# A change to a kernel

A Trainium2 kernel in Tile. Each change is traced through the code before it is run; then its result is given, and at the end why.

## The inputs

From the reference program:

~~~python
kernel_name = 'mk_flamingo_gated_d4_seqx_r8_1a2d3a'
~~~

The reference program's inputs, by name, type and shape:

~~~text
x: float32 [128, 64, 128]
ctx_768: float32 [128, 64, 96]
mask_BxS2_bk0: bool [128, 64]
mask_BxS2_bf1: bool [128, 64]
g_xattn: float32 [4]
g_ffn: float32 [4]
L0_xattn_W_q: float32 [128, 512]
L0_xattn_W_k: float32 [96, 512]
L0_xattn_W_v: float32 [96, 512]
L0_xattn_W_o: float32 [512, 128]
L0_xattn_b_o: float32 [128]
L0_ffn_sim_matrix: float32 [128, 16]
L0_ffn_gates: float32 [16]
L0_ffn_q_proj: float32 [16, 128, 64]
L0_ffn_k_proj: float32 [16, 128, 64]
L0_ffn_v_proj: float32 [16, 128, 64]
L0_ffn_o_proj: float32 [16, 64, 128]
L1_xattn_Wq: float32 [128, 512]
L1_xattn_Wk: float32 [96, 512]
L1_xattn_Wv: float32 [96, 512]
L1_xattn_Wo: float32 [512, 128]
L1_xattn_bo: float32 [128]
L1_ffn_w_freq_real: float32 [128, 128]
L1_ffn_w_freq_imag: float32 [128, 128]
L1_ffn_bias: float32 [128]
L2_xattn_Wq: float32 [128, 128]
L2_xattn_bq: float32 [128]
L2_xattn_Wk: float32 [96, 128]
L2_xattn_bk: float32 [128]
L2_xattn_Wv: float32 [96, 128]
L2_xattn_bv: float32 [128]
L2_xattn_Wo: float32 [128, 128]
L2_xattn_bo: float32 [128]
L2_ffn_gate_w: float32 [32, 128]
L2_ffn_gate_bias: float32 [32]
L2_ffn_expert_gate: float32 [32, 64, 128]
L2_ffn_expert_up: float32 [32, 64, 128]
L2_ffn_expert_down: float32 [32, 128, 64]
L2_ffn_shared_gate: float32 [128, 128]
L2_ffn_shared_up: float32 [128, 128]
L2_ffn_shared_down: float32 [128, 128]
L3_xattn_g_norm: float32 [128]
L3_xattn_null_kv: float32 [2, 64]
L3_xattn_Wq: float32 [128, 1024]
L3_xattn_Wkv: float32 [96, 2048]
L3_xattn_Wout: float32 [1024, 128]
L3_xattn_g_out: float32 [128]
L3_ffn_U1: float32 [128, 32]
L3_ffn_V1: float32 [32, 512]
L3_ffn_b1: float32 [512]
L3_ffn_U2: float32 [512, 32]
L3_ffn_V2: float32 [32, 128]
L3_ffn_b2: float32 [128]
~~~

## The kernel

This version passes the check below. Parts that the changes do not touch are left out, as marked.

~~~python
from contextlib import ExitStack
import numpy as np
import concourse.bass as bass
import concourse.tile as tile
from concourse import bass_utils, mybir
from concourse._compat import with_exitstack
F32 = mybir.dt.float32
U8 = mybir.dt.uint8
U32 = mybir.dt.uint32
AF = mybir.ActivationFunctionType
ALU = mybir.AluOpType
AX = mybir.AxisListType
P = 128
NB, SQ, DM = 128, 64, 128
DC = 96
NTOK = NB * SQ
NT = NTOK // P
NP = NT // 2
NG = NT // 4
FMAX = float(np.finfo(np.float32).max)
EPS = 1e-5
class Cols:
    def __init__(self, **widths):
        self.at, n = {}, 0
        for k, w in widths.items():
            self.at[k] = (n, n + w)
            n += w
        self.n = n
# ... lines 29 to 38 stand in the diff
    "cst": Cols(ident=128, ones=128, iota=16, tri=16, causal=128),
    "row": Cols(gx=4, gf=4, b0=128, b1=128, b1f=128, b2=128, b3f=128, gates=16, gb=32, nk=64, go=128),
}
@with_exitstack
def flamingo_kernel(ctx: ExitStack, tc: tile.TileContext, a: dict, out: bass.AP):
    nc = tc.nc
    vec, act, pool, pe = nc.vector, nc.scalar, nc.gpsimd, nc.tensor
    const = ctx.enter_context(tc.tile_pool(name="const", bufs=1))
    wpool = ctx.enter_context(tc.tile_pool(name="weights", bufs=1))
    psum = ctx.enter_context(tc.tile_pool(name="psum", bufs=1, space=bass.MemoryType.PSUM))
    def bank(name):
        return psum.tile([P, 512], F32, tag="one", name=name, bufs=4)
    def banks(name):
        return psum.tile([P, 2, 512], F32, tag="two", name=name, bufs=2)
    def views(t, key):
        return {k: t[:, lo:hi] for k, (lo, hi) in LAY[key].at.items()}
    def weights(key, queue=nc.sync):
        tag = "wx" if key.endswith("x") else "wf"
        t = wpool.tile([P, LAY[key].n], F32, tag=tag, name=f"w_{key}")
        queue.dma_start(out=t, in_=a[key])
        return views(t, key)
    def load(t, key, lo, hi, rows=slice(None)):
        nc.sync.dma_start(out=t, in_=a[key][rows, lo:hi])
    cst_t = const.tile([P, LAY["cst"].n], F32, name="cst_t")
    cst = views(cst_t, "cst")
    ident = cst["ident"]
# ... lines 65 to 67 left out
    ctxT = const.tile([DC + 1, NTOK], F32, name="ctxT")
    x_out = out.rearrange("b s c -> (b s) c").rearrange("(t p) c -> p t c", p=P)
    W = {}
# ... lines 71 to 91 left out
        for lo, hi in ((512, 1024), (1024, 2048)):
# ... lines 93 to 95 left out
        for lo, hi in ((2048, 4096), (4096, 8192)):
# ... lines 97 to 99 left out
    tg = const.tile([P, 8], F32, name="tg")
    act.activation(tg, row_t[:, 0:8], AF.Tanh)
    gbias = {}
    def gated_bias(key):
        if key not in gbias:
            n = dict(b0=0, b1=1, b1f=5, b2=2, b3f=7, go=3)[key]
            gbias[key] = const.tile([P, DM], F32, name=f"gbias_{key}")
            dve.tensor_scalar(gbias[key], row[key], tg[:, n:n + 1], None, ALU.mult)
        return gbias[key]
    nhalf = const.tile([P, 4], F32, name="nhalf")
    pool.memset(nhalf, -0.5)
    def bc(ap, axis, n):
        shape = list(ap.shape)
        shape.insert(axis, n)
        return ap.unsqueeze(axis).to_broadcast(shape)
# ... lines 115 to 128 left out
    dve, actor, gps, mat, sp = engines = [InOrder(e) for e in (vec, act, pool, pe, nc.sync)]
    def opened(name, bufs=1, side=None):
        pl = tc.tile_pool(name=name, bufs=bufs, side=side, reuse_waits="tile")
        return pl
    RIGHT = "right"
# ... lines 134 to 136 left out
        def step(self):
            if self.front:
                self.front = next(self.gen)
# ... lines 140 to 143 left out
        def __init__(self, engines, wk, late, w, off, p, name, qs, ks, mask=None, null=None, vrows=DC):
# ... lines 145 to 148 left out
        def new(self, tag, shape, bufs=1):
            return self.home.get(tag, self.wk).tile(shape, F32, tag=tag, name=f"{tag}_{self.name}", bufs=bufs)
# ... lines 151 to 205 left out
        def power(self):
            s16 = self.s.rearrange("p a r k -> p (a r) k")
            self.act.activation(s16, s16, AF.Exp)
        def divide(self):
            s16 = self.s.rearrange("p a r k -> p (a r) k")
            den, rec = self.new("den", [P, 16]), self.new("rec", [P, 16])
            self.dve.tensor_reduce(den, s16, AX.X, ALU.add)
            self.dve.reciprocal(rec, den)
            self.at = self.s if self.null is None else self.new("at", [P, 8, 2, 64])
            self.pool.tensor_tensor(self.at.rearrange("p a r k -> p (a r) k"), s16[:, :, 0:64], bc(rec, 2, 64), ALU.mult)
        def turn(self):
            self.aT = self.new("aT", [P, 2, 4, P])
            for t in range(2):
                ps = bank(f"psa_{self.name}_{t}")
                for j in range(4):
                    self.pe.transpose(ps[:, j * P:(j + 1) * P], self.at[:, t * 4 + j].rearrange("p r k -> p (r k)"), ident)
                self.act.copy(self.aT[:, t].rearrange("p j q -> p (j q)"), ps)
# ... lines 223 to 247 left out
        def new(self, tag, shape, bufs=1):
            return self.wk.tile(shape, F32, tag=tag, name=f"{tag}_{self.name}", bufs=bufs)
# ... lines 250 to 292 left out
    def cross(key, gate, bias, masked, nxt, ahead, start, mixed=False):
        yield False
        w = W[key]
        with opened(f"{key}_3") as late, opened(f"{key}_2") as wk, opened(f"{key}_1") as one:
# ... lines 297 to 302 left out
            N = [Norm(engines, wk, f"{key}_{p}") for p in range(NP)]
            xp = [x[:, 2 * p:2 * p + 2, :] for p in range(NP)]
            def norm(p, N=N, bias=bias, tag="ln_xn"):
                N[p].scaled(xp[p], tag)
                gps.tensor_tensor(xp[p], xp[p], bc(gated_bias(bias), 1, 2), ALU.add)
            def add(p):
                ps = bank(f"pso_{key}_{p}")
                H[p].project(ps)
                add_pair(p, ps, gate)
# ... lines 312 to 356 left out
    def l0_ffn(ahead):
        w = W["l0f"]
        XS = 5
        with opened("l0f_0", side=RIGHT) as fr:
# ... lines 361 to 366 left out
            dve.tensor_tensor(sq, w["sim"], w["sim"], ALU.mult)
# ... lines 368 to 377 left out
            dve.tensor_tensor(simn[:, 0:16], w["sim"], sr, ALU.mult)
            yield True
            st = [{} for _ in range(NG)]
            def small(g, tag, shape, dt=F32, bufs=1):
                st[g][tag] = wk.tile(shape, dt, tag=tag, name=f"{tag}_l0f_{g}", bufs=bufs)
                return st[g][tag]
# ... lines 384 to 386 left out
            def big(g, tag, bufs=1):
                st[g][tag] = homes[tag in FRONT].tile([P, 512], F32, tag=HOME.get(tag, tag), name=f"{tag}_l0f_{g}", bufs=bufs)
                return st[g][tag]
# ... lines 390 to 406 left out
            def norm(g):
                t0 = 4 * g
                xn = big(g, "xn").rearrange("p (t c) -> p t c", c=P)
                for t in range(4):
                    actor.activation(xn[:, t, :], x[:, t0 + t, :], AF.Identity, bias=st[g]["nb"][:, t:t + 1],
                                   scale=st[g]["rr"][:, t:t + 1])
            def transposes(g):
                xn = st[g]["xn"].rearrange("p (t c) -> p t c", c=P)
                ps = bank(f"psx_l0f_{g}")
                for t in range(4):
                    mat.transpose(ps[:, t * P:(t + 1) * P], xn[:, t, :], ident)
                actor.copy(big(g, "xT", 3), ps)
# ... lines 419 to 426 left out
            def router(g):
# ... lines 428 to 437 left out
                m8, ix = small(g, "m8", [P, 4, 8]), small(g, "ix", [P, 4, 8], U32)
# ... lines 439 to 457 left out
            def spread(g):
# ... lines 459 to 465 left out
            def fetch(g):
                wv = st[g]["wd"].rearrange("(j r) q -> r j q", r=2)
# ... lines 468 to 484 left out
            with opened("l0f_2") as wk2, opened("l0f_wb") as wbp:
# ... lines 486 to 488 left out
                def weigh(g, c, flip):
                    xs = wk2.tile([P, 2, 512], F32, tag="xs", name=f"xs_l0f_{g}_{c}_{flip}", bufs=XS)
                    dve.tensor_tensor(xs, st[g][f"wb{c}{flip}"], bc(st[g]["xT"], 1, 2), ALU.mult)
                    st[g][f"xs{c}{flip}"] = xs
                def qkv(g, c):
# ... lines 494 to 496 left out
                    xs = [[st[g][f"xs{c}{flip}"][:, i, :] for flip in range(2)] for i in range(2)]
# ... lines 498 to 502 left out
                    for i in range(2):
                        j = 2 * c + i
                        for flip in range(2):
                            mat.matmul(acc[flip * 64:(flip + 1) * 64, 1, :], lhsT=w[("va", "vb")[flip]][:, j * 64:(j + 1) * 64],
                                       rhs=xs[i][flip], start=j == 0, stop=j == 7)
                def leave(g):
                    acc = st[g]["qkv"]
                    actor.activation(big(g, "qT")[0:64, :], acc[0:64, 0, :], AF.Copy, scale=0.125)
                    actor.copy(big(g, "kT")[0:64, :], acc[64:128, 0, :])
                    actor.copy(big(g, "vT"), acc[:, 1, :])
                def scores(g):
                    S = st[g]
                    ps = S["pss"] = bank(f"pss_l0f_{g}")
                    for t in range(4):
                        cols = slice(t * P, (t + 1) * P)
# ... lines 518 to 526 stand in the diff
                    m, den = small(g, "m", [P, 4]), small(g, "den", [P, 4])
                    dve.tensor_reduce(m, s, AX.X, ALU.max)
                    dve.tensor_scalar(m, m, -1.0, None, ALU.mult)
                    at = big(g, "at")
                    for t in range(4):
                        actor.activation(at[:, t * P:(t + 1) * P], s[:, t, :], AF.Exp, bias=m[:, t:t + 1], accum_out=den[:, t:t + 1])
                def divide(g):
                    S = st[g]
                    rec = small(g, "rec", [P, 4])
                    dve.reciprocal(rec, S["den"])
                    for t in range(4):
                        cols = slice(t * P, (t + 1) * P)
                        actor.activation(S["at"][:, cols], S["at"][:, cols], AF.Copy, scale=rec[:, t:t + 1])
                def turn(g):
                    S = st[g]
                    ps = bank(f"psa_l0f_{g}")
                    for t in range(4):
                        mat.transpose(ps[:, t * P:(t + 1) * P], S["at"][:, t * P:(t + 1) * P], ident)
                    actor.copy(big(g, "aT"), ps)
                def heads(g):
                    S = st[g]
# ... lines 548 to 554 stand in the diff
                    dve.tensor_tensor(mix, st[g][f"wb{c}0"], bc(st[g]["oT"], 1, 2), ALU.mult)
                    st[g][f"mix{c}"] = mix
                def experts(g, c):
                    if c == 0:
                        st[g]["yo"] = bank(f"psy_l0f_{g}")
                    for i in range(2):
                        j = 2 * c + i
                        mat.matmul(st[g]["yo"], lhsT=w["o"][:, j * P:(j + 1) * P], rhs=st[g][f"mix{c}"][:, i, :],
                                  start=j == 0, stop=j == 7)
                def rows(g):
                    actor.copy(big(g, "ys"), st[g]["yo"])
                def back(g):
                    ys = st[g]["ys"]
                    ps = st[g]["psback"] = bank(f"psback_l0f_{g}")
                    for t in range(4):
                        mat.transpose(ps[:, t * P:(t + 1) * P], ys[:, t * P:(t + 1) * P], ident)
                def add(g):
                    xs = x[:, 4 * g:4 * g + 4, :].rearrange("p t c -> p (t c)")
                    dve.scalar_tensor_tensor(xs, st[g]["psback"], tg[:, 4:5], xs, ALU.mult, ALU.add)
                    st[g].clear()
                PLAN = [
# ... lines 576 to 579 left out
                    (0, qkv, 3), (-1, mixed, 0), (-1, mixed, 1), (0, leave), (-1, experts, 0), (-1, mixed, 2),
                    (-1, experts, 1), (-1, mixed, 3), (-1, experts, 2), (1, weigh, 0, 0), (1, weigh, 0, 1),
                    (-1, experts, 3), (-1, rows), (3, statistics), (3, norm),
                ]
                fetch(0)
                weigh(0, 0, 0)
                weigh(0, 0, 1)
                for i in range(NG + 2):
                    for n, (lag, f, *more) in enumerate(PLAN):
                        if 0 <= i + lag < NG:
                            f(i + lag, *more)
                        if i == n == 0:
                            router(1)
                            spread(1)
                            fetch(1)
                    if i == 1:
# ... lines 596 to 795 stand in the diff
        BIG = 3.0e38
        ahead().step()
        with opened("l2f_0", 2, RIGHT) as fr:
            homes = {True: fr}
            MAIN = ("ys",)
            st = [{} for _ in range(NG)]
            def new(g, tag, shape, dt=F32, bufs=2):
                st[g][tag] = homes[tag not in MAIN].tile(shape, dt, tag=tag, name=f"{tag}_l2f_{g}", bufs=bufs)
                return st[g][tag]
            def statistics(g):
                sts, mv = new(g, "sts", [P, 4, 6]), new(g, "mv", [P, 4, 2])
                for t in range(4):
                    dve.bn_stats(sts[:, t, :], x[:, 4 * g + t, :])
                for t in range(4):
                    dve.bn_aggr(mv[:, t, :], sts[:, t, :])
                rs, rr = new(g, "rs", [P, 4]), new(g, "rr", [P, 4])
                gps.tensor_scalar(rs, mv[:, :, 1], EPS, None, ALU.add)
                gps.tensor_tensor(rr, rs, nhalf, ALU.pow)
            def norm(g):
                xn = new(g, "xn", [P, 4, P], bufs=1)
                for t in range(4):
                    dve.tensor_scalar(xn[:, t, :], x[:, 4 * g + t, :], st[g]["mv"][:, t, 0:1], st[g]["rr"][:, t:t + 1],
                                      ALU.subtract, ALU.mult)
            def transposes(g):
                ps = bank(f"psx_l2f_{g}")
                for t in range(4):
                    mat.transpose(ps[:, t * P:(t + 1) * P], st[g]["xn"][:, t, :], ident)
                actor.copy(new(g, "xT", [P, 512]), ps)
            def logits(g):
                ps = st[g]["psl"] = bank(f"psl_l2f_{g}")
                for t in range(4):
                    mat.matmul(ps[32 * t:32 * t + 32, 0:P], lhsT=w["gw"], rhs=st[g]["xT"][:, t * P:(t + 1) * P],
                               start=True, stop=True)
                actor.copy(new(g, "lgT", [P, P], bufs=1), ps[:, 0:P])
            def sigmoid(g):
                mat.transpose(st[g]["psl"][:, P:2 * P], st[g]["lgT"], ident)
# ... lines 832 to 838 stand in the diff
                    dve.max(m8[:, i, :], c8[:, i, :])
# ... lines 840 to 846 stand in the diff
                dve.tensor_tensor(eq.rearrange("p t a b -> p t (a b)"), eq.rearrange("p t a b -> p t (a b)"),
                                  bc(cst["tri"], 1, 4), ALU.mult)
                dve.tensor_tensor(gt.rearrange("p t a b -> p (t a b)"), gt.rearrange("p t a b -> p (t a b)"),
                                  eq.rearrange("p t a b -> p (t a b)"), ALU.add)
                dve.tensor_reduce(rank, gt.rearrange("p t a b -> p (t a) b"), AX.X, ALU.add)
                dve.tensor_scalar(gm, rank, 2.0, None, ALU.is_lt)
            def best_experts(g):
                mk, b8, rp = st[g]["mk"], new(g, "b8", [P, 4, 8]), new(g, "rp", [P, 4, 32])
                dve.copy_predicated(mk.rearrange("p t (g e) -> p (t g) e", e=8), bc(st[g]["gm"], 2, 8),
                                    st[g]["ch"].rearrange("p t (g e) -> p (t g) e", e=8))
                for t in range(4):
                    dve.max(b8[:, t, :], mk[:, t, :])
# ... lines 859 to 863 left out
                dve.tensor_tensor(wt, rp, st[g]["sc"], ALU.mult)
# ... lines 865 to 869 left out
            def spread(g):
# ... lines 871 to 877 left out
            def fetch(g):
                wv = st[g]["wd"].rearrange("(j r) q -> r j q", r=2)
# ... lines 880 to 884 left out
            def hidden(g, j):
                xT = st[g]["xT"]
# ... lines 887 to 906 left out
            def leave(g):
                actor.copy(new(g, "ys", [P, 512]), st[g]["yo"])
            def rows(g):
# ... lines 910 to 912 left out
            def add(g):
                xs = x[:, 4 * g:4 * g + 4, :].rearrange("p t c -> p (t c)")
                dve.scalar_tensor_tensor(xs, st[g]["psback"], tg[:, 6:7], xs, ALU.mult, ALU.add)
                st[g].clear()
            PLAN = {
# ... lines 918 to 945 left out
    def l3_cross(ahead):
        w = W["l3x"]
        rs = (64 ** -0.5) ** 0.5
        one = ctx.enter_context(opened("l3x_0", side=RIGHT))
# ... lines 950 to 962 left out
        ps = bank("psnv")
# ... lines 964 to 970 left out
        N = [Norm(engines, one, f"l3x_{p}") for p in range(NP)]
# ... lines 972 to 1028 left out
    def l3_ffn(ahead):
        w = {}
        with opened("l3f_0", 2, RIGHT) as wk, ExitStack() as stack:
# ... lines 1032 to 1041 left out
                rs, rr = (wk.tile([P, 4], F32, tag=k, name=f"{k}_{nm}") for k in ("rs", "rr"))
# ... lines 1043 to 1048 left out
                xn = st[i]["xn", c] = wk.tile([P, 4, P], F32, tag="xn", name=f"xn_l3f_{g}")
# ... lines 1050 to 1054 left out
            def transposes(i, c):
                ps = bank(f"psx_l3f_{4 * i + c}")
                for t in range(4):
                    mat.transpose(ps[:, t * P:(t + 1) * P], st[i]["xn", c][:, t, :], ident)
                xT = st[i]["xT", c] = wk.tile([P, 512], F32, tag="xT", name=f"xT_l3f_{4 * i + c}", bufs=4)
                actor.copy(xT, ps)
# ... lines 1061 to 1084 left out
            def leave(i):
                st[i]["qT"] = wk2.tile([P, 512], F32, tag="qT", name=f"qT_l3f_{i}")
                actor.copy(st[i]["qT"], st[i]["psq"])
            def out_(i):
                for k in range(2):
                    pss = {c: bank(f"psy_l3f_{i}_{c}") for c in (2 * k, 2 * k + 1)}
                    for t in range(4):
                        cols = slice(t * P, (t + 1) * P)
                        for c in pss:
                            rows = slice(32 * c, 32 * c + 32)
                            mat.matmul(pss[c][:, cols], lhsT=st[i]["qT"][rows, cols], rhs=w["v2"][rows, :],
                                       start=True, stop=True)
                    for c in pss:
                        t0 = 16 * i + 4 * c
                        xs = x[:, t0:t0 + 4, :].rearrange("p t c -> p (t c)")
                        dve.scalar_tensor_tensor(xs, pss[c], tg[:, 7:8], xs, ALU.mult, ALU.add)
                        nc.sync.dma_start(out=x_out[:, t0:t0 + 4, :], in_=x[:, t0:t0 + 4, :])
            for n in range(-7, NG + 2):
                if n == -1:
                    w.update(W["l3f"])
                    wk2 = stack.enter_context(opened("l3f_2", 2))
# ... lines 1106 to 1123 left out
    def ahead(n):
        return lambda: layers[n + 1]
# ... lines 1126 to 1140 left out
    for k, (lo, hi) in LAY[key].at.items():
        m = _rows(np.asarray(parts[k], np.float32).reshape(-1, hi - lo))
        got.append(m)
    return np.ascontiguousarray(np.concatenate(got, axis=1))
# ... lines 1145 to 1148 left out
def _layout(i):
    f = {}
    f["x"] = i["x"].reshape(NT, P, DM).transpose(1, 0, 2).reshape(P, NT * DM)
    f["ctxT"] = np.concatenate([i["ctx_768"].reshape(NTOK, DC).T, np.ones((1, NTOK), np.float32)])
    for name, key in (("m0", "mask_BxS2_bk0"), ("m1", "mask_BxS2_bf1")):
        f[name] = i[key].reshape(NT, 2, SQ).transpose(1, 0, 2).reshape(2, NT * SQ)
    f["l0x"] = _pack("l0x", q=i["L0_xattn_W_q"], k=i["L0_xattn_W_k"], v=_v_cols(i["L0_xattn_W_v"]),
                     o=_o_rows(i["L0_xattn_W_o"]))
    f["l1x"] = _pack("l1x", q=i["L1_xattn_Wq"], k=i["L1_xattn_Wk"], v=_v_cols(i["L1_xattn_Wv"]),
                     o=_o_rows(i["L1_xattn_Wo"]))
    def halves(m, flip):
        m = m.reshape(8, 2, P, -1)
        a = np.concatenate([m[:, flip, :64], m[:, 1 - flip, 64:]], axis=1)
        return a.transpose(1, 0, 2).reshape(P, -1)
    qk = np.concatenate([i["L0_ffn_q_proj"], i["L0_ffn_k_proj"]], axis=2)
# ... lines 1164 to 1178 stand in the diff
                     sg=i["L2_ffn_shared_gate"].T, su=i["L2_ffn_shared_up"].T, sd=i["L2_ffn_shared_down"].T)
    wkv, wo = i["L3_xattn_Wkv"], i["L3_xattn_Wout"]
    nk, nv = i["L3_xattn_null_kv"]
    f["l3x"] = _pack("l3x", q=i["L3_xattn_Wq"], k=wkv[:, :1024],
                     v=np.concatenate([np.concatenate([_v_cols(wkv[:, c:c + 512]) for c in (1024, 1536)], axis=1),
                                       np.tile(nv, 16)[None]]),
                     o=np.concatenate([_o_rows(wo[c:c + 512]) for c in (0, 512)], axis=1),
                     gn=i["L3_xattn_g_norm"][:, None], nv=np.concatenate([nv, nv])[:, None])
    f["l3f"] = _pack("l3f", u1=i["L3_ffn_U1"], v1=np.tile(i["L3_ffn_V1"], (4, 1)),
                     u2=i["L3_ffn_U2"].reshape(4, P, 32).transpose(1, 0, 2).reshape(P, -1),
                     v2=np.tile(i["L3_ffn_V2"], (4, 1)), b1=i["L3_ffn_b1"].reshape(4, P).T)
    f["cst"] = _pack("cst", ident=np.eye(P), ones=np.ones((P, P)), iota=np.tile(np.arange(16), (P, 1)),
                     tri=np.tile(np.tril(np.ones((4, 4)), -1).reshape(1, 16), (P, 1)),
                     causal=np.kron(np.eye(2), np.tril(np.ones((SQ, SQ)))))
    vecs = dict(gx=i["g_xattn"], gf=i["g_ffn"], b0=i["L0_xattn_b_o"], b1=i["L1_xattn_bo"], b1f=i["L1_ffn_bias"],
                b2=i["L2_xattn_bo"], b3f=i["L3_ffn_b2"], gates=i["L0_ffn_gates"], gb=i["L2_ffn_gate_bias"],
# ... lines 1195 to 1209 left out
~~~

## The check

Each version is built for the chip and then run in the instruction-level simulator with its race detector on. The run must end, and the outputs must be finite and agree with the reference within bounds. A version can fail by a data race, a semaphore race, a deadlock, NaN or inf, wrong values, a read of memory that it has not written, or a refusal by the build. The simulator fills memory that was never written with NaN and refuses most reads of bytes that still belong to an earlier tile. Tile gives a tile its slot at its first write; tiles of one tag take their slots in the order in which the code first writes them, while other ready work may be reordered; a deadlock over slots is found when the kernel is built.

## Change 1, to the kernel above

~~~diff
--- before.py
+++ after.py
@@ -29,10 +29,10 @@
 XA = dict(q=512, k=512, v=512, o=512)
 LAY = {
     "l0x": Cols(**XA),
-    "l0f": Cols(qa=8 * 128, qb=8 * 128, va=8 * 64, vb=8 * 64, o=8 * 128, sim=16, st=128),
+    "l0f": Cols(qa=8 * 128, qb=8 * 128, va=8 * 64, vb=8 * 64, o=8 * 128, sim=16, st=64),
     "l1x": Cols(**XA),
     "l1f": Cols(re=128, im=128, dc=128, ds=128, dn=128),
-    "l2x": Cols(q=128, k=128, v=128, o=128, bq=1, bd=4),
+    "l2x": Cols(q=128, k=128, v=128, o=128, bq=1, bd=4, hot=62, ex=128, own=4),
     "l2f": Cols(gw=32, g=2048, u=2048, d=2048, sg=128, su=128, sd=128),
     "l3x": Cols(q=1024, k=1024, v=1024, o=1024, gn=1, nv=1),
     "l3f": Cols(u1=32, v1=512, u2=128, v2=128, b1=4),
@@ -518,9 +518,9 @@
                         mat.matmul(ps[:, cols], lhsT=S["qT"][0:64, cols], rhs=S["kT"][0:64, cols], start=True, stop=True)
                     ps = bank(f"psvd_l0f_{g}")
                     for t in range(4):
-                        cols = slice(t * P, (t + 1) * P)
-                        mat.matmul(ps[:, cols], lhsT=S["vT"][:, cols], rhs=w["st"], start=True, stop=True)
-                    actor.copy(big(g, "vd"), ps)
+                        mat.matmul(ps[:, t * 64:(t + 1) * 64], lhsT=S["vT"][:, t * P:(t + 1) * P], rhs=w["st"],
+                                   start=True, stop=True)
+                    actor.copy(big(g, "vd")[:, 0:256], ps[:, 0:256])
                 def softmax(g):
                     S = st[g]
                     dve.copy_predicated(s, bc(causal, 1, 4), S["pss"].rearrange("p (t k) -> p t k", k=P))
@@ -548,7 +548,9 @@
                     ps = bank(f"pso_l0f_{g}")
                     for t in range(4):
                         cols = slice(t * P, (t + 1) * P)
-                        mat.matmul(ps[:, cols], lhsT=S["vd"][:, cols], rhs=S["aT"][:, cols], start=True, stop=True)
+                        for half in range(2):
+                            mat.matmul(ps[half * 64:(half + 1) * 64, cols], lhsT=S["vd"][:, t * 64:(t + 1) * 64],
+                                       rhs=S["aT"][:, cols], start=True, stop=True)
                     actor.copy(big(g, "oT"), ps)
                 def mixed(g, c):
                     mix = wk2.tile([P, 2, 512], F32, tag="xs", name=f"mix_l0f_{g}_{c}", bufs=XS)
@@ -596,200 +598,216 @@
                         W["l1x"] = weights("l1x", sp)
     def l2_cross(ahead):
         stack = ExitStack()
-        with opened("l2x_0", 2, RIGHT) as wk:
-            w_t = wk.tile([P, LAY["l2x"].n], F32, name="w_l2x", bufs=1)
-            load(w_t, "l2x", 0, LAY["l2x"].n)
-            w = views(w_t, "l2x")
-            bqs = wk.tile([P, 1], F32, name="bqs", bufs=1)
-            dve.tensor_scalar(bqs, w["bq"], 8 ** -0.5, None, ALU.mult)
-            v = wk.tile([P, 4, 4, 2, 32], F32, name="vz", bufs=1)
-            gps.memset(v, 0.0)
-            hot = wk.tile([P, 2, 32], F32, name="hot_v", bufs=1)
-            gps.memset(hot, 0.0)
+        keep = ctx.enter_context(opened("l2x_v", 1, RIGHT))
+        early, late = ExitStack(), ExitStack()
+        wk = early.enter_context(opened("l2x_0", 2, RIGHT))
+        w_t = keep.tile([P, LAY["l2x"].n], F32, name="w_l2x")
+        load(w_t, "l2x", 0, LAY["l2x"].n)
+        w = views(w_t, "l2x")
+        bqs = wk.tile([P, 1], F32, name="bqs", bufs=1)
+        dve.tensor_scalar(bqs, w["bq"], 8 ** -0.5, None, ALU.mult)
+        v = keep.tile([P, 4, 4, 2, 32], F32, name="vz")
+        gps.memset(v, 0.0)
+        hot = [w["hot"][:, 30 - 2 * a:62 - 2 * a] for a in range(8)]
+        wv = w["v"].rearrange("p (c r d) -> p r c d", r=2, d=8)
+        yield True
+        cm = wk.tile([DC + 1, NB], F32, name="cm", bufs=1)
+        for c in range(4):
+            b0 = slice(c * NB // 4, (c + 1) * NB // 4)
+            dve.tensor_reduce(cm[:, b0], ctxT[:, c * NTOK // 4:(c + 1) * NTOK // 4].rearrange("p (b k) -> p b k", k=SQ),
+                              AX.X, ALU.add)
+            yield True
+        dve.tensor_scalar(cm, cm, 1.0 / SQ, None, ALU.mult)
+        ps = bank("psvm")
+        mat.matmul(ps[:, 0:NB], lhsT=w["v"][0:DC + 1, :], rhs=cm, start=True, stop=True)
+        vmT = keep.tile([P, NB], F32, name="vmT")
+        actor.copy(vmT, ps[:, 0:NB])
+        yield True
+        sg, su = [{} for _ in range(NG)], [{} for _ in range(NP)]
+        def small(g, tag, shape):
+            sg[g][tag] = wk.tile(shape, F32, tag=tag, name=f"{tag}_l2x_{g}")
+            return sg[g][tag]
+        def statistics(g):
+            sts, mv = small(g, "sts", [P, 4, 6]), small(g, "mv", [P, 4, 2])
+            for t in range(4):
+                dve.bn_stats(sts[:, t, :], x[:, 4 * g + t, :])
+            for t in range(4):
+                dve.bn_aggr(mv[:, t, :], sts[:, t, :])
+            rs, rr, nb = small(g, "rs", [P, 4]), small(g, "rr", [P, 4]), small(g, "nb", [P, 4])
+            gps.tensor_scalar(rs, mv[:, :, 1], EPS, None, ALU.add)
+            gps.tensor_tensor(rr, rs, nhalf, ALU.pow)
+            gps.tensor_tensor(nb, mv[:, :, 0], rr, ALU.mult)
+            gps.tensor_scalar(nb, nb, -1.0, None, ALU.mult)
+        def norm(g):
+            xn = sg[g]["xn"] = wk.tile([P, 4, P], F32, tag="xn", name=f"xn_l2x_{g}", bufs=1)
+            for t in range(4):
+                actor.activation(xn[:, t, :], x[:, 4 * g + t, :], AF.Identity, bias=sg[g]["nb"][:, t:t + 1],
+                                 scale=sg[g]["rr"][:, t:t + 1])
+            xs = x[:, 4 * g:4 * g + 4, :]
+            gps.tensor_tensor(xs, xs, bc(gated_bias("b2"), 1, 4), ALU.add)
+        def transposes(g):
+            ps = bank(f"psx_l2x_{g}")
+            for t in range(4):
+                mat.transpose(ps[:, t * P:(t + 1) * P], sg[g]["xn"][:, t, :], ident)
+            xT = sg[g]["xT"] = wk.tile([P, 512], F32, tag="xT", name=f"xT_l2x_{g}", bufs=1)
+            actor.copy(xT, ps)
+        def qk(g):
+            ps = bank(f"psq_l2x_{g}")
+            mat.matmul(ps, lhsT=w["q"], rhs=sg[g]["xT"], start=True, stop=True)
+            qT = sg[g]["q"] = wk.tile([P, 512], F32, tag="qT", name=f"qT_l2x_{g}")
+            actor.activation(qT, ps, AF.Identity, bias=bqs, scale=8 ** -0.5)
+            ps = bank(f"psk_l2x_{g}")
+            mat.matmul(ps, lhsT=w["k"][0:DC + 1, :], rhs=ctxT[:, g * 512:(g + 1) * 512], start=True, stop=True)
+            kT = sg[g]["k"] = wk.tile([P, 512], F32, tag="kT", name=f"kT_l2x_{g}")
+            actor.copy(kT, ps)
+        def spread(u):
+            for t in range(2):
+                q0 = (u % 2) * 256 + t * P
+                kb = su[u]["kb", t] = wk.tile([P, 2, 4, SQ], F32, tag="kb", name=f"kb_l2x_{u}_{t}")
+                gps.tensor_tensor(kb, bc(sg[u // 2]["k"][:, q0:q0 + P].rearrange("p (b k) -> p b k", k=SQ), 2, 4),
+                                  bc(bc(w["bd"], 1, 2), 3, SQ), ALU.mult)
+        def scores(u):
+            su[u]["sc"] = sc = [banks(f"sc_l2x_{u}_{i}") for i in range(2)]
+            for t in range(2):
+                q0 = (u % 2) * 256 + t * P
+                for b in range(2):
+                    for c in range(4):
+                        rows = slice(32 * c, 32 * c + 32)
+                        mat.matmul(sc[c // 2][b * 64:(b + 1) * 64, c % 2, t * 256:(t + 1) * 256],
+                                   lhsT=sg[u // 2]["q"][rows, q0 + b * SQ:q0 + (b + 1) * SQ],
+                                   rhs=su[u]["kb", t][rows, b].rearrange("p h k -> p (h k)"), start=True, stop=True)
+        def count(u, i):
+            actor.activation(junk, su[u]["sc"][i].rearrange("p c k -> p (c k)"), AF.Exp,
+                             accum_out=cnt[:, 2 * u + i:2 * u + i + 1])
+        def clamp(u, i):
+            if "s" not in su[u]:
+                su[u]["s"] = wk2.tile([P, 2, 16, SQ], F32, tag="s", name=f"s_l2x_{u}", bufs=3)
+            dve.tensor_scalar(
+                su[u]["s"][:, :, 8 * i:8 * i + 8, :].rearrange("p t (c h) k -> p c t (h k)", h=4),
+                su[u]["sc"][i].rearrange("p c (t k) -> p c t k", t=2), 10000.0, -10000.0, ALU.min, ALU.max)
+        def largest(u):
+            su[u]["m"] = wk2.tile([P, 32], F32, tag="m", name=f"m_l2x_{u}")
+            dve.tensor_reduce(su[u]["m"], su[u]["s"].rearrange("p t h k -> p (t h) k"), AX.X, ALU.max)
+        def less(u, t):
+            s = su[u]["s"]
+            gps.tensor_tensor(s[:, t], s[:, t], bc(su[u]["m"][:, 16 * t:16 * t + 16], 2, SQ), ALU.subtract)
+        def power(u, t):
+            s = su[u]["s"][:, t].rearrange("p h k -> p (h k)")
+            actor.activation(s, s, AF.Exp)
+        def values(u):
+            ps = bank(f"psv_l2x_{u}")
+            for b in range(4):
+                b0 = u * 256 + b * SQ
+                for r in range(2):
+                    mat.matmul(ps[r * 64:(r + 1) * 64, b * 64:(b + 1) * 64], lhsT=ctxT[:, b0:b0 + SQ],
+                               rhs=wv[0:DC + 1, r], start=True, stop=True)
+            su[u]["psv"] = ps
+        def place(u):
+            ps = su[u]["psv"]
             for r in range(2):
+                rows = slice(r * 64, r * 64 + 64)
+                flat = v[rows].rearrange("p b c j m -> p (b c j m)")
                 for j in range(2):
-                    gps.memset(hot[r * 64:(r + 1) * 64, j, 16 * j + 8 * r:16 * j + 8 * r + 8], 1.0)
-            wv = w["v"].rearrange("p (c r d) -> p r c d", r=2, d=8)
-            yield True
-            cm = wk.tile([DC + 1, NB], F32, name="cm", bufs=1)
-            for c in range(4):
-                b0 = slice(c * NB // 4, (c + 1) * NB // 4)
-                dve.tensor_reduce(cm[:, b0], ctxT[:, c * NTOK // 4:(c + 1) * NTOK // 4].rearrange("p (b k) -> p b k", k=SQ),
-                                  AX.X, ALU.add)
-                yield True
-            dve.tensor_scalar(cm, cm, 1.0 / SQ, None, ALU.mult)
-            ps = bank("psvm")
-            mat.matmul(ps[:, 0:NB], lhsT=w["v"][0:DC + 1, :], rhs=cm, start=True, stop=True)
-            vmT0 = wk.tile([P, NB], F32, name="vmT0", bufs=1)
-            actor.copy(vmT0, ps[:, 0:NB])
-            yield True
-            sg, su = [{} for _ in range(NG)], [{} for _ in range(NP)]
-            def small(g, tag, shape):
-                sg[g][tag] = wk.tile(shape, F32, tag=tag, name=f"{tag}_l2x_{g}")
-                return sg[g][tag]
-            def statistics(g):
-                sts, mv = small(g, "sts", [P, 4, 6]), small(g, "mv", [P, 4, 2])
-                for t in range(4):
-                    dve.bn_stats(sts[:, t, :], x[:, 4 * g + t, :])
-                for t in range(4):
-                    dve.bn_aggr(mv[:, t, :], sts[:, t, :])
-                rs, rr, nb = small(g, "rs", [P, 4]), small(g, "rr", [P, 4]), small(g, "nb", [P, 4])
-                gps.tensor_scalar(rs, mv[:, :, 1], EPS, None, ALU.add)
-                gps.tensor_tensor(rr, rs, nhalf, ALU.pow)
-                gps.tensor_tensor(nb, mv[:, :, 0], rr, ALU.mult)
-                gps.tensor_scalar(nb, nb, -1.0, None, ALU.mult)
-            def norm(g):
-                xn = sg[g]["xn"] = wk.tile([P, 4, P], F32, tag="xn", name=f"xn_l2x_{g}", bufs=1)
-                for t in range(4):
-                    actor.activation(xn[:, t, :], x[:, 4 * g + t, :], AF.Identity, bias=sg[g]["nb"][:, t:t + 1],
-                                     scale=sg[g]["rr"][:, t:t + 1])
-                xs = x[:, 4 * g:4 * g + 4, :]
-                gps.tensor_tensor(xs, xs, bc(gated_bias("b2"), 1, 4), ALU.add)
-            def transposes(g):
-                ps = bank(f"psx_l2x_{g}")
-                for t in range(4):
-                    mat.transpose(ps[:, t * P:(t + 1) * P], sg[g]["xn"][:, t, :], ident)
-                xT = sg[g]["xT"] = wk.tile([P, 512], F32, tag="xT", name=f"xT_l2x_{g}", bufs=1)
-                actor.copy(xT, ps)
-            def qk(g):
-                ps = bank(f"psq_l2x_{g}")
-                mat.matmul(ps, lhsT=w["q"], rhs=sg[g]["xT"], start=True, stop=True)
-                qT = sg[g]["q"] = wk.tile([P, 512], F32, tag="qT", name=f"qT_l2x_{g}")
-                actor.activation(qT, ps, AF.Identity, bias=bqs, scale=8 ** -0.5)
-                ps = bank(f"psk_l2x_{g}")
-                mat.matmul(ps, lhsT=w["k"][0:DC + 1, :], rhs=ctxT[:, g * 512:(g + 1) * 512], start=True, stop=True)
-                kT = sg[g]["k"] = wk.tile([P, 512], F32, tag="kT", name=f"kT_l2x_{g}")
-                actor.copy(kT, ps)
-            def spread(u):
-                for t in range(2):
-                    q0 = (u % 2) * 256 + t * P
-                    kb = su[u]["kb", t] = wk.tile([P, 2, 4, SQ], F32, tag="kb", name=f"kb_l2x_{u}_{t}")
-                    gps.tensor_tensor(kb, bc(sg[u // 2]["k"][:, q0:q0 + P].rearrange("p (b k) -> p b k", k=SQ), 2, 4),
-                                      bc(bc(w["bd"], 1, 2), 3, SQ), ALU.mult)
-            def scores(u):
-                su[u]["sc"] = sc = [banks(f"sc_l2x_{u}_{i}") for i in range(2)]
-                for t in range(2):
-                    q0 = (u % 2) * 256 + t * P
-                    for b in range(2):
+                    o0 = 48 * j + 8 * r
+                    dve.tensor_copy(flat.rearrange("p (n m) -> p n m", m=64)[:, :, o0:o0 + 8],
+                                    ps[rows, 0:256].rearrange("p (n j d) -> p n j d", j=2, d=8)[:, :, j, :])
+        def turn(u, t):
+            aT = su[u]["aT", t] = wk2.tile([P, 8, P], F32, tag="aT", name=f"aT_l2x_{u}_{t}")
+            for i in range(2):
+                ps = bank(f"psa_l2x_{u}_{t}_{i}")
+                for j in range(4):
+                    h = 2 * (4 * i + j)
+                    mat.transpose(ps[:, j * P:(j + 1) * P],
+                                  su[u]["s"][:, t, h:h + 2, :].rearrange("p h k -> p (h k)"), ident)
+                copy = dve.tensor_copy if t == i == 1 else actor.copy
+                copy(aT[:, 4 * i:4 * i + 4, :].rearrange("p j q -> p (j q)"), ps)
+        def heads(u):
+            ps = su[u]["o"] = bank(f"pso_l2x_{u}")
+            for t in range(2):
+                for b in range(2):
+                    for j in range(2):
                         for c in range(4):
-                            rows = slice(32 * c, 32 * c + 32)
-                            mat.matmul(sc[c // 2][b * 64:(b + 1) * 64, c % 2, t * 256:(t + 1) * 256],
-                                       lhsT=sg[u // 2]["q"][rows, q0 + b * SQ:q0 + (b + 1) * SQ],
-                                       rhs=su[u]["kb", t][rows, b].rearrange("p h k -> p (h k)"), start=True, stop=True)
-            def count(u, i):
-                actor.activation(junk, su[u]["sc"][i].rearrange("p c k -> p (c k)"), AF.Exp,
-                                 accum_out=cnt[:, 2 * u + i:2 * u + i + 1])
-            def clamp(u, i):
-                if "s" not in su[u]:
-                    su[u]["s"] = wk2.tile([P, 2, 16, SQ], F32, tag="s", name=f"s_l2x_{u}", bufs=3)
-                dve.tensor_scalar(
-                    su[u]["s"][:, :, 8 * i:8 * i + 8, :].rearrange("p t (c h) k -> p c t (h k)", h=4),
-                    su[u]["sc"][i].rearrange("p c (t k) -> p c t k", t=2), 10000.0, -10000.0, ALU.min, ALU.max)
-            def largest(u):
-                su[u]["m"] = wk2.tile([P, 32], F32, tag="m", name=f"m_l2x_{u}")
-                dve.tensor_reduce(su[u]["m"], su[u]["s"].rearrange("p t h k -> p (t h) k"), AX.X, ALU.max)
-            def less(u, t):
-                s = su[u]["s"]
-                gps.tensor_tensor(s[:, t], s[:, t], bc(su[u]["m"][:, 16 * t:16 * t + 16], 2, SQ), ALU.subtract)
-            def power(u, t):
-                s = su[u]["s"][:, t].rearrange("p h k -> p (h k)")
-                actor.activation(s, s, AF.Exp)
-            def values(u):
-                ps = bank(f"psv_l2x_{u}")
-                for b in range(4):
-                    b0 = u * 256 + b * SQ
-                    for r in range(2):
-                        mat.matmul(ps[r * 64:(r + 1) * 64, b * 64:(b + 1) * 64], lhsT=ctxT[:, b0:b0 + SQ],
-                                   rhs=wv[0:DC + 1, r], start=True, stop=True)
-                su[u]["psv"] = ps
-            def place(u):
-                ps = su[u]["psv"]
-                for r in range(2):
-                    rows = slice(r * 64, r * 64 + 64)
-                    flat = v[rows].rearrange("p b c j m -> p (b c j m)")
-                    for j in range(2):
-                        o0 = 48 * j + 8 * r
-                        dve.tensor_copy(flat.rearrange("p (n m) -> p n m", m=64)[:, :, o0:o0 + 8],
-                                        ps[rows, 0:256].rearrange("p (n j d) -> p n j d", j=2, d=8)[:, :, j, :])
-            def turn(u, t):
-                aT = su[u]["aT", t] = wk2.tile([P, 8, P], F32, tag="aT", name=f"aT_l2x_{u}_{t}")
-                for i in range(2):
-                    ps = bank(f"psa_l2x_{u}_{t}_{i}")
-                    for j in range(4):
-                        h = 2 * (4 * i + j)
-                        mat.transpose(ps[:, j * P:(j + 1) * P],
-                                      su[u]["s"][:, t, h:h + 2, :].rearrange("p h k -> p (h k)"), ident)
-                    actor.copy(aT[:, 4 * i:4 * i + 4, :].rearrange("p j q -> p (j q)"), ps)
-            def heads(u):
-                ps = su[u]["o"] = bank(f"pso_l2x_{u}")
+                            mat.matmul(ps[32 * c:32 * c + 32, t * P + b * 64:t * P + b * 64 + 64],
+                                       lhsT=v[:, 2 * t + b, c, j, :],
+                                       rhs=su[u]["aT", t][:, 2 * c + j, b * 64:(b + 1) * 64],
+                                       start=j == 0, stop=j == 1)
+            for a in range(8):
                 for t in range(2):
                     for b in range(2):
-                        for j in range(2):
-                            for c in range(4):
-                                mat.matmul(ps[32 * c:32 * c + 32, t * P + b * 64:t * P + b * 64 + 64],
-                                           lhsT=v[:, 2 * t + b, c, j, :],
-                                           rhs=su[u]["aT", t][:, 2 * c + j, b * 64:(b + 1) * 64],
-                                           start=j == 0, stop=j == 1)
-                for t in range(2):
-                    for j in range(2):
-                        for c in range(4):
-                            mat.matmul(ps[32 * c:32 * c + 32, 256 + t * P:256 + (t + 1) * P],
-                                       lhsT=hot[:, j, :], rhs=su[u]["aT", t][:, 2 * c + j, :], start=j == 0, stop=j == 1)
-            def divide(u):
-                rec = wk2.tile([P, 256], F32, tag="rec", name=f"rec_l2x_{u}", bufs=1)
-                dve.reciprocal(rec, su[u]["o"][:, 256:512])
-                dve.tensor_tensor(oT[:, u * 256:(u + 1) * 256], su[u]["o"][:, 0:256], rec, ALU.mult)
-                su[u].clear()
-            PLAN = [
-                ("u", 0, count, 0), ("u", 0, clamp, 1), ("u", 0, clamp, 0), ("u", 0, count, 1),
-                ("u", -3, heads), ("g", 3, qk), ("u", -1, power, 0), ("u", -1, power, 1),
-                ("u", -2, values), ("u", -2, turn, 0), ("u", 1, scores), ("u", -2, turn, 1), ("g", 4, transposes),
-                ("u", 0, largest), ("u", 0, less, 0), ("u", 0, less, 1), ("u", -2, place), ("u", 2, spread),
-                ("u", -3, divide), ("g", 6, statistics), ("g", 5, norm),
-            ]
-            def period(i):
-                for kind, lag, f, *more in PLAN:
-                    n = i + lag
-                    if 0 <= n < NP and (kind == "u" or n % 2 == 0):
-                        f(n if kind == "u" else n // 2, *more)
-            for i in range(-6, -1):
-                period(i)
-                yield i < -2
-            one = stack.enter_context(opened("l2x_1"))
-            W["l3x"] = weights("l3x")
-            oT = one.tile([P, NTOK], F32, name="oT_all")
-            cnt = one.tile([P, NT], F32, name="cnt")
-            vmT = one.tile([P, NB], F32, name="vmT")
-            actor.copy(vmT, vmT0)
-            wo = one.tile([P, P], F32, name="wo_l2x")
-            actor.copy(wo, w["o"])
-            with opened("l2x_2", 2, RIGHT) as wk2:
-                junk = wk2.tile([P, 1024], mybir.dt.bfloat16, name="junk", bufs=1)
-                for i in range(-1, NP + 3):
-                    period(i)
-        good = one.tile([P, NT], F32, name="good")
-        dve.tensor_tensor(good, cnt, cnt, ALU.is_equal)
-        tot = one.tile([P, 1], F32, name="tot")
-        dve.tensor_reduce(tot, good, AX.X, ALU.add)
-        ps = bank("psnan")
-        mat.matmul(ps[:, 0:1], lhsT=cst["ones"], rhs=tot, start=True, stop=True)
-        bad = one.tile([P, 1], U8, name="bad")
-        dve.tensor_scalar(bad, ps[:, 0:1], float(P * NT), None, ALU.is_lt)
-        psf = {}
-        for n in range(NG // 2 + 1):
-            if n < NG // 2:
-                og = oT[:, n * 1024:(n + 1) * 1024]
-                dve.copy_predicated(og.rearrange("p (b q) -> p b q", q=SQ), bc(bad.to_broadcast([P, 16]), 2, SQ),
-                                    bc(vmT[:, 16 * n:16 * n + 16], 2, SQ))
-                psf[n] = banks(f"psf_{n}")
-                for t in range(8):
-                    mat.matmul(psf[n][:, t // 4, t % 4 * P:(t % 4 + 1) * P], lhsT=og[:, t * P:(t + 1) * P], rhs=wo,
-                               start=True, stop=True)
-            if n >= 1:
-                xs = x[:, 8 * n - 8:8 * n, :].rearrange("p t c -> p (t c)")
-                dve.scalar_tensor_tensor(xs, psf.pop(n - 1).rearrange("p k c -> p (k c)"), tg[:, 2:3], xs, ALU.mult, ALU.add)
-                ahead().step()
-                ahead().step()
+                        c0 = 64 * t + 32 * b
+                        mat.matmul(ps[c0:c0 + 32, 256:320], lhsT=hot[a],
+                                   rhs=su[u]["aT", t][:, a, b * 64:(b + 1) * 64], start=a == 0, stop=a == 7)
+        def invert(u):
+            rec = wk2.tile([P, SQ], F32, tag="rec", name=f"rec_l2x_{u}", bufs=1)
+            dve.reciprocal(rec, su[u]["o"][:, 256:320])
+            own = su[u]["own"] = wk2.tile([P, 4, SQ], F32, tag="own", name=f"own_l2x_{u}", bufs=1)
+            gps.tensor_tensor(own, bc(rec, 1, 4), bc(w["own"], 2, SQ), ALU.mult)
+        def expand(u):
+            mat.matmul(su[u]["o"][:, 256:512], lhsT=w["ex"], rhs=su[u]["own"].rearrange("p a q -> p (a q)"),
+                       start=True, stop=True)
+        def divide(u):
+            cols = slice(u * 256, (u + 1) * 256)
+            actor.copy(oT[:, cols], su[u]["o"][:, 256:512])
+            dve.tensor_tensor(oT[:, cols], su[u]["o"][:, 0:256], oT[:, cols], ALU.mult)
+            su[u].clear()
+        PLAN = [
+            ("u", 0, count, 0), ("u", 0, clamp, 1), ("u", 0, clamp, 0), ("u", 0, count, 1),
+            ("u", -3, heads), ("u", -3, invert), ("g", 3, qk), ("u", -1, power, 0), ("u", -1, power, 1),
+            ("u", -2, values), ("u", -2, turn, 0), ("u", 1, scores), ("u", -2, turn, 1), ("u", -3, expand), ("g", 4, transposes),
+            ("u", 0, largest), ("u", 0, less, 0), ("u", 0, less, 1), ("u", -2, place), ("u", 2, spread),
+            ("u", -3, divide), ("g", 6, statistics), ("g", 5, norm),
+        ]
+        def period(i):
+            for kind, lag, f, *more in PLAN:
+                n = i + lag
+                if 0 <= n < NP and (kind == "u" or n % 2 == 0):
+                    f(n if kind == "u" else n // 2, *more)
+        for i in range(-6, -1):
+            period(i)
+            yield i < -2
+        one = stack.enter_context(opened("l2x_1"))
+        W["l3x"] = weights("l3x")
+        oT = one.tile([P, NTOK], F32, name="oT_all")
+        cnt = one.tile([P, NT], F32, name="cnt")
+        wk2 = late.enter_context(opened("l2x_2", 2))
+        junk = wk2.tile([P, 1024], mybir.dt.bfloat16, name="junk", bufs=1)
+        for i in range(-1, NP):
+            period(i)
+        early.close()
+        bad, psf = one.tile([P, 1], U8, name="bad"), {}
+        def check():
+            good, tot = one.tile([P, NT], F32, name="good"), one.tile([P, 1], F32, name="tot")
+            dve.tensor_tensor(good, cnt, cnt, ALU.is_equal)
+            dve.tensor_reduce(tot, good, AX.X, ALU.add)
+            ps = bank("psnan")
+            mat.matmul(ps[:, 0:1], lhsT=cst["ones"], rhs=tot, start=True, stop=True)
+            dve.tensor_scalar(bad, ps[:, 0:1], float(P * NT), None, ALU.is_lt)
+        def leave(g):
+            og = oT[:, g * 512:(g + 1) * 512]
+            dve.copy_predicated(og.rearrange("p (b q) -> p b q", q=SQ), bc(bad.to_broadcast([P, 8]), 2, SQ),
+                                bc(vmT[:, 8 * g:8 * g + 8], 2, SQ))
+            psf[g] = bank(f"psf_{g}")
+            for t in range(4):
+                cols = slice(t * P, (t + 1) * P)
+                mat.matmul(psf[g][:, cols], lhsT=og[:, cols], rhs=w["o"], start=True, stop=True)
+        def add(g):
+            xs = x[:, 4 * g:4 * g + 4, :].rearrange("p t c -> p (t c)")
+            dve.scalar_tensor_tensor(xs, psf.pop(g), tg[:, 2:3], xs, ALU.mult, ALU.add)
+        def groups(lo, hi):
+            for g in range(lo, hi):
+                if g < NG:
+                    leave(g)
+                if 0 <= g - 2 < NG:
+                    add(g - 2)
+                    ahead().step()
+        check()
+        period(NP)
+        groups(0, 5)
+        period(NP + 1)
+        groups(5, 10)
+        period(NP + 2)
+        groups(10, NG + 2)
+        late.close()
         stack.close()
     def l2_ffn(ahead):
         w = W["l2f"]
@@ -832,7 +850,7 @@
                 actor.activation(new(g, "sc", [P, 4, 32]).rearrange("p t e -> p (t e)"), st[g]["psl"][:, P:2 * P], AF.Sigmoid)
                 gps.memset(new(g, "mk", [P, 4, 32]), 0.0)
             def groups(g):
-                ch, m8, gs = new(g, "ch", [P, 4, 32]), new(g, "m8", [P, 16, 8]), new(g, "gs", [P, 4, 4])
+                ch, m8, gs = new(g, "ch", [P, 4, 32]), new(g, "m8", [P, 16, 8], bufs=1), new(g, "gs", [P, 4, 4])
                 dve.tensor_tensor(ch, st[g]["sc"], bc(row["gb"], 1, 4), ALU.add)
                 c8 = ch.rearrange("p t (g e) -> p (t g) e", e=8)
                 for i in range(16):
@@ -840,7 +858,8 @@
                 dve.tensor_tensor(gs.rearrange("p t g -> p (t g)"), m8[:, :, 0], m8[:, :, 1], ALU.add)
             def best_groups(g):
                 gs = st[g]["gs"]
-                gt, eq, rank = new(g, "gt", [P, 4, 4, 4]), new(g, "eq", [P, 4, 4, 4]), new(g, "rank", [P, 16])
+                gt, eq = (new(g, k, [P, 4, 4, 4], bufs=1) for k in ("gt", "eq"))
+                rank = new(g, "rank", [P, 16])
                 gm = new(g, "gm", [P, 16], U8)
                 dve.tensor_tensor(gt, bc(gs, 2, 4), bc(gs, 3, 4), ALU.is_gt)
                 dve.tensor_tensor(eq, bc(gs, 2, 4), bc(gs, 3, 4), ALU.is_equal)
@@ -1164,15 +1183,21 @@
     f["l0f"] = _pack("l0f", qa=halves(qk, 0), qb=halves(qk, 1),
                      va=halves(i["L0_ffn_v_proj"], 0), vb=halves(i["L0_ffn_v_proj"], 1),
                      o=i["L0_ffn_o_proj"].reshape(8, P, P).transpose(1, 0, 2).reshape(P, -1),
-                     sim=i["L0_ffn_sim_matrix"], st=np.tile(np.eye(64), (2, 2)))
+                     sim=i["L0_ffn_sim_matrix"], st=np.tile(np.eye(64), (2, 1)))
     n = np.arange(P)
     ang = 2 * np.pi * (np.outer(n, n) % P) / P
     f["l1f"] = _pack("l1f", re=i["L1_ffn_w_freq_real"], im=i["L1_ffn_w_freq_imag"],
                      dc=np.cos(ang), ds=np.sin(ang), dn=-np.cos(ang))
+    ones, heads = np.zeros((2, 64, 62)), np.zeros((32, P))
+    for r in range(2):
+        ones[r, :, [30 + r, 46 + r]] = 1
+    for h in range(16):
+        heads[h, 8 * h:8 * h + 8] = 1
     f["l2x"] = _pack("l2x", q=i["L2_xattn_Wq"],
                      k=np.concatenate([i["L2_xattn_Wk"], i["L2_xattn_bk"][None]]),
                      v=np.concatenate([i["L2_xattn_Wv"], i["L2_xattn_bv"][None]]), o=i["L2_xattn_Wo"],
-                     bq=i["L2_xattn_bq"][:, None], bd=np.tile(np.repeat(np.eye(4), 8, axis=0), (4, 1)))
+                     bq=i["L2_xattn_bq"][:, None], bd=np.tile(np.repeat(np.eye(4), 8, axis=0), (4, 1)),
+                     hot=ones.reshape(P, 62), ex=np.tile(heads, (4, 1)), own=np.repeat(np.eye(4), 32, axis=0))
     f["l2f"] = _pack("l2f", gw=i["L2_ffn_gate_w"].T,
                      g=i["L2_ffn_expert_gate"].reshape(2048, P).T, u=i["L2_ffn_expert_up"].reshape(2048, P).T,
                      d=i["L2_ffn_expert_down"].transpose(0, 2, 1).reshape(16, P, P).transpose(1, 0, 2).reshape(P, -1),
~~~

### Trace

1. Hunks in order.
 - LAY: `l0f` `st` goes from 128 to 64; `l2x` gains `hot=62, ex=128, own=4` (711 floats).
 - l0_ffn `scores`: `psvd` columns 0:256 only, `vd` 0:256.
 - l0_ffn `heads`: two matmuls per tile, to partitions 0:64 and 64:128.
 - l2_cross: pools `l2x_v` (RIGHT, kept by `ctx`), `l2x_0` (in `early`), `l2x_2` (left, in `late`). Denominators move to `ps[c0:c0+32, 256:320]`, then `invert`, `expand`, `divide`. One `turn` copy moves to `dve`. The tail interleaves `groups` with the last periods, and `psf` moves from tag "two" to tag "one".
 - l2_ffn: `m8`, `gt`, `eq` become single-buffered.
 - `_layout`: new constants.

2. Does the narrowed l0f `st` still give the right values? `st` is `np.tile(np.eye(64), (2, 1))`, shape 128×64, so vd for tile t is [128 tokens, 64] at `t*64`. `heads` uses `lhsT=S["vd"][:, t * 64:(t + 1) * 64]` and writes both 64-row halves. The old tile doubled the columns, so both halves held the same product. Columns 256:512 of `vd` are unwritten, and t=3 reads only up to 256. The values match.

3. Are the `hot` windows right? Ones sit at columns 30+r and 46+r for rows r*64+k. Window a is `30-2a:62-2a`: a=0 gives 30:62, a=7 gives 16:48, both inside 62. The local positions are 2a+r and 16+2a+r, at most 31. So row m of a block holds the denominator of head m%16, and rows 16 to 31 are positive copies. `aT` chunk a holds heads 2a and 2a+1, which agrees.

4. Do the open accumulation groups of `heads` clear each other? Four (t,b) groups run with a outermost, at partitions 0, 32, 64 and 96. The Trainium skill states that a first matmul clears bits over the bank in the written quadrants only, so groups in different quadrants are independent. The earlier groups at columns 0:256 are finished, and clearing bits leaves data alone.

5. Does `expand` pick the right reciprocal? `own[p,a,q] = rec[p,q]` for p//32==a, else 0. `ex` has row 32a+h set on channels 8h:8h+8, with rows 16 to 31 of each block zero. Output (d, a*64+q) is therefore 1/den of head d//8, batch a=2t+b. The columns agree with `t * P + b * 64`. All 128 partitions of 256:320 are written, and each denominator contains exp(0), so no zero times inf arises. `divide` reads one PSUM operand and `oT` in SBUF, which is legal. `invert` on gps touches SBUF only.

6. Is anything of `l2x_0` read after `early.close()`? It closes after period 31 (NT=64, NP=32, NG=16). In period 32 the possible calls are heads(29), invert(29), power(31), values(30), turn(30), expand(29), place(30), divide(29). spread(34) and scores(33) are out of range. `w`, `v` and `vmT` live in `l2x_v`; `s`, `aT`, `rec` and `own` live in `l2x_2`. Nothing reads the closed pool.

7. Space: about 7.4 KiB persists in `l2x_v`, and `l2x_2` (about 35 KiB) now overlaps the first l2f steps. The single-buffered l2f tiles give back about 1 KiB. The other pools are not printed, so the total cannot be formed.

8. Do the four slots of tag "one" suffice in an ordinary period? Take a middle trip, i=10: heads(7) takes `pso`; the qk call is skipped because 13 is odd; values(8) takes `psv`; turn(8,0) and turn(8,1) take `psa` in the two remaining slots. `pso` is released by divide(7), `psv` by place(8), both late. Two held plus two rotating works.

9. Do they suffice in the tail, with `psf` now on the same tag? `groups(0, 5)`: g=0 leaves psf0; g=1 psf1; g=2 psf2 and add(0); g=3 psf3 and add(1); g=4 psf4 and add(2). At its end psf3 and psf4 are still to be added, since add(3) stands in `groups(5, 10)`.

10. Next, `period(NP + 1)`, i=33: heads(30) takes `pso_30`, invert(30), values(31) takes `psv_31` (31 < 32, so it runs). The tiles not yet released are psf3, psf4, pso_30 and psv_31: four of four. Then turn(31,0) wants `psa_31_0_0` for its first transpose.

11. Can any holder be released without that transpose?
 - pso_30 needs divide(30), which needs expand(30), whose matmul stands after all of turn on `mat`.
 - psv_31 needs place(31) on `dve`. The new `copy = dve.tensor_copy if t == i == 1 else actor.copy` puts a `dve` copy of `psa_31_1_1` ahead of place(31).
 - psf3 and psf4 need add(3) and add(4) on `dve`, behind that copy too.
 
 Every release therefore stands behind a psa tile that needs a slot, provided `InOrder(e)` holds each engine to code order. That class is left out; its name, and its wrapping of vec, act, pool, pe and sync, say so. If `dve` could be reordered, place(31) would be ready after values and could free a slot.

12. Does the other split have the trouble? After `groups(5, 10)` psf8 and psf9 are pending; period 34 runs heads(31) with no values or turn, so three slots suffice. Steady `groups` holds three. Period 32 starts with no psf pending.

13. The l2f single buffers: each of `m8`, `gt`, `eq` has its readers inside the function that fills it. Nothing waits in a circle there.

14. Weighing: arithmetic, constants, quadrants and pool lifetimes close. The slot count at period 33 does not: psf3, psf4, pso_30 and psv_31 fill the tag, and the new `dve` copy in turn locks place behind it. The forecast is a slot cycle found at build, with doubt only from the unseen `InOrder` and, less, the unsummed space.

Verdict before the run: it deadlocks (chance of passing: 27 in 100).

### Result

The version deadlocked.

~~~text
DeadlockException: Deadlock detected!
Tile w_l3f_24601 (needed by I-24602, InstDMACopy from kernel.py::58) is waiting for a slot of tag 'wf' of pool 'weights' (bufs=1); all of that tag's slots are held by w_l2f_8956.
Tile psa_l2x_31_0_0_19773 (needed by I-19774, InstMatmult from kernel.py::124) is waiting for a slot of tag 'one' of pool 'psum' (bufs=4); all of that tag's slots are held by psf_3_19669, psf_4_19681, pso_l2x_30_19694, psv_l2x_31_19763.
If the tiles on a line above must be live at the same time, raise bufs= for their tag or give some of them another tag.
  line 1231, in kernel: with tile.TileContext(nc) as tc:
~~~

## Trying a fix

Steps 9 to 11 of the trace found this fault. The second line of the message names their four holders of tag 'one', psf_3, psf_4, pso_l2x_30 and psv_l2x_31, and the waiter psa_l2x_31_0_0. The first line, w_l3f behind w_l2f on tag 'wf', likely only follows from it. A repair must release both psf tiles before period 33.

~~~diff
--- before.py
+++ after.py
@@ -795,8 +795,8 @@
             dve.scalar_tensor_tensor(xs, psf.pop(g), tg[:, 2:3], xs, ALU.mult, ALU.add)
         def groups(lo, hi):
-            for g in range(lo, hi):
-                if g < NG:
+            for g in range(lo, hi + 2):
+                if g < hi:
                     leave(g)
-                if 0 <= g - 2 < NG:
+                if g - 2 >= lo:
                     add(g - 2)
                     ahead().step()
@@ -807,5 +807,5 @@
         groups(5, 10)
         period(NP + 2)
-        groups(10, NG + 2)
+        groups(10, NG)
         late.close()
         stack.close()
~~~

Each call of groups now drains its own psf tiles, so period 33 starts with none: pso_30 and psv_31 leave two slots for the psa tiles. Each of the 16 groups is still left and added once, with one ahead().step() after each add. Before period 33 there are now five such steps instead of three, and a left-out l2f step could hold a bank. The larger doubt is the SBUF total. Chance of passing: 80 in 100.

The patched version passed the check.

The run confirms that the patched version builds and gives right values; it was not run on a chip. The patch cures the fault and keeps every hunk, giving up only the carrying of two `psf` tiles over periods 33 and 34. "A repair must release both psf tiles" is false: with one released, and no l2f step holding a bank of the tag meanwhile, the psa tiles take turns in its slot. The cause's reading of 'wf' was a guess at left-out lines, marked likely. The space total fits the build.

## Why change 1 failed

The deciding rule comes from the code and the message: a tile waits when all slots of its tag are held, and here each release stands behind work that needs a `psa` tile, either in its own engine's order or in that of an engine whose result it needs.

In the kernel before change 1, `psf` used tag "two" and came after all periods, and `turn` copied only with `actor`.

On a chip. The build stops while the instructions are being ordered, so no program exists and nothing reaches a chip.

The trace in hindsight. Steps 9 to 11 decided it and hold. Step 7 is false in "about 7.4 KiB persists in `l2x_v`": 711 + 1024 + 128 floats are 7452 bytes, about 7.3 KiB. Step 11 rested on the left-out class `InOrder`; the deadlock fits its assumption of code order on `dve`. The space total was left open in step 7; the patched version, which changes no SBUF tile, passed the build.

To carry over. When interleaved pieces of code share a tag, count against `bufs` the tiles not yet released at each hand-over together with those that the next piece holds at once. If they fill it, check that some holder can be released without work that needs the waiting tile or a later one of that tag, following both each engine's order and the results that the release waits for.
